# A change to a kernel

A Trainium2 kernel in Tile for eight cores. Each change is traced through the code before it is run; then its result is given, and at the end why.

## The inputs

From the reference program:

~~~python
kernel_name = 'mk_cond_seq_d2_seqx_r4_20015c'
~~~

The reference program's inputs, by name, type and shape, before any split over the cores:

~~~text
x: bfloat16 [8, 512, 288]
cond_1152: bfloat16 [8, 288]
L0_cond_P: bfloat16 [288, 64]
L0_cond_W: bfloat16 [2016, 288]
L0_cond_b: bfloat16 [2016]
L1_cond_w_adaln: bfloat16 [288, 1728]
L1_cond_b_adaln: bfloat16 [1728]
L1_cond_w_qkv: bfloat16 [288, 864]
L1_cond_b_qkv: bfloat16 [864]
L1_cond_w_proj: bfloat16 [288, 288]
L1_cond_b_proj: bfloat16 [288]
L1_cond_w_gate: bfloat16 [288, 4]
L1_cond_w1: bfloat16 [4, 288, 1152]
L1_cond_b1: bfloat16 [4, 1152]
L1_cond_w2: bfloat16 [4, 1152, 288]
L1_cond_b2: bfloat16 [4, 288]
~~~

## The kernel

This version passes the check below. Lines that stand in the diff are not repeated here, as marked.

~~~python
import numpy as np
from concourse import mybir
import concourse.bass as bass
F = mybir.dt.float32
BF = mybir.dt.bfloat16
H = mybir.dt.float16
I32 = mybir.dt.int32
A = mybir.AluOpType
AF = mybir.ActivationFunctionType
AX = mybir.AxisListType
# ... lines 11 to 62 stand in the diff
        SY.dma_start(out=wqkv[:], in_=ins["L1_cond_w_qkv"][:, :].rearrange("(k p) n -> p k n", p=96))
        bada_r = res.tile([18, 96], BF, name="bada_r")
# ... lines 65 to 77 stand in the diff
        bv_1 = res.tile([1, 288], BF, name="bv_1")
        SY.dma_start(out=bv_1[:], in_=bqkv[576:864].rearrange("(o f) -> o f", o=1))
        bp_1 = res.tile([1, 288], BF, name="bp_1")
        SY.dma_start(out=bp_1[:], in_=ins["L1_cond_b_proj"][:].rearrange("(o f) -> o f", o=1))
        wproj = res.tile([96, 3, 288], BF, name="wproj")
        SY.dma_start(out=wproj[:], in_=ins["L1_cond_w_proj"][:, :].rearrange("(k p) n -> p k n", p=96))
        wgate = res.tile([96, 3, 4], BF, name="wgate")
# ... lines 85 to 137 stand in the diff
                    T.transpose(out=wt_ps[:, k, 126 * t:126 * t + 126], in_=W_sb[:, t, 96 * k:96 * k + 96],
# ... lines 139 to 149 stand in the diff
                (rs,) = cc.sems
                inc = cc.remote_dma_broadcast_einops(vdram[:, :], vs[:], remote_sem=rs, rearrange="R S f -> S R f")
                cc.wait_inc(rs, inc, acquire=[vdram[:, :]])
            Au = p1.tile([64, 64], F, name="Au", bufs=1)
            V.memset(Au[:, 0:1], 0.0)
            G.indirect_dma_start(out=Au[:, 1:64], out_offset=None,
                                 in_=vdram[:, :].rearrange("r (f o) -> (r f) o", o=1),
                                 in_offset=bass.IndirectOffsetOnAxis(ap=idx[:, 0:1], axis=0),
                                 bounds_check=2015 - 62)
            g_ps = ps1.tile([64, 64], F, name="g_ps", tag="ch")
# ... lines 160 to 172 stand in the diff
            mm(gd_ps[:], lhsT=G_sb[:], rhs=X[:], start=True, stop=True)
            Msb = p1.tile([64, 64], F, name="Msb", bufs=2)
# ... lines 175 to 272 stand in the diff
            e0 = p1.tile([64, 64], F, name="e0", bufs=1)
            o0 = p1.tile([64, 64], F, name="o0", bufs=1)
            QQ = p1.tile([64, 128], F, name="QQ", bufs=1)
# ... lines 276 to 337 stand in the diff
            T.transpose(out=bt_ps[:], in_=bada_r[:], identity=identb[0:18, 0:18])
            badaT = p1.tile([96, 18], F, name="badaT", bufs=1)
            S.copy(badaT[:], bt_ps[:])
            mc_ps = ps1.tile([96, 18], F, name="mc_ps", tag="mi")
            for v6 in (0, 1, 3, 4):
                for m in range(3):
                    col = 288 * v6 + 96 * m
                    for k in range(3):
                        mm(mc_ps[:, 3 * v6 + m:3 * v6 + m + 1], lhsT=wada[:, k, col:col + 96], rhs=sO[:, k:k + 1],
                           start=(k == 0), stop=(k == 2))
            modc = res.tile([96, 18], F, name="modc")
            for lo_ in (0, 9):
                V.tensor_tensor(out=modc[:, lo_:lo_ + 6], in0=mc_ps[:, lo_:lo_ + 6], in1=badaT[:, lo_:lo_ + 6], op=A.add)
                V.tensor_scalar(out=modc[:, lo_ + 3:lo_ + 6], in0=modc[:, lo_ + 3:lo_ + 6], scalar1=1.0, scalar2=None, op0=A.add)
            gb = []
            for v6, nm in ((2, "gmsa"), (5, "gmlp")):
                gp = ps1.tile([128, 288], F, name="gp", tag="mi")
                for k in range(3):
                    mm(gp[:], lhsT=sOb[:, k, :], rhs=wada[:, k, 288 * v6:288 * v6 + 288], start=(k == 0), stop=False)
                mm(gp[:], lhsT=ones1[0:1, :], rhs=bada_1[0:1, 288 * v6:288 * v6 + 288], start=False, stop=True)
                gt = res.tile([128, 288], F, name=nm)
# ... lines 359 to 382 stand in the diff
            xh = pool.tile([128, 4, 288], H, name="xh")
# ... lines 384 to 400 stand in the diff
            q_sb = p2.tile([128, 4, 512], H, name="q_sb")
# ... lines 402 to 426 stand in the diff
                for i in range(2):
# ... lines 428 to 433 stand in the diff
                        for j in range(4):
                            sp = ps3.tile([128, 512], F, name="sp", tag="mx")
# ... lines 436 to 442 stand in the diff
                    V.tensor_tensor(out=qa[:], in0=mp[:], in1=q_sb[:, g, :], op=A.add)
                    return qa
                def exp_pass(g, qa):
                    op_ = ps3.tile([128, 4, 4, 20], F, name="op_", bufs=1)
                    for jp in range(2):
                        pts = []
                        for kc in range(4):
                            sT = ps3.tile([128, 2, 512], F, name="sT")
                            for jj in range(2):
                                j = 2 * jp + jj
                                mm(sT[:, jj, :], lhsT=k_sb[32 * j:32 * j + 19, g, 128 * kc:128 * kc + 128],
                                   rhs=qa[32 * j:32 * j + 19, :], start=True, stop=True)
                            pt = p3.tile([128, 2, 512], BF, name="pt", bufs=8)
                            S.activation(pt[:], sT[:], AF.Exp)
                            pts.append(pt)
                        for jj in range(2):
                            j = 2 * jp + jj
                            for qc in range(4):
                                for kc in range(4):
                                    mm(op_[:, qc, j, 0:19], lhsT=pts[kc][:, jj, 128 * qc:128 * qc + 128],
                                       rhs=va[:, kc, 4 * g + j, 0:19], start=(kc == 0), stop=(kc == 3))
                    rc = p3.tile([128, 4, 4, 1], F, name="rc")
                    V.reciprocal(rc[:], op_[:, :, :, 18:19])
# ... lines 466 to 476 stand in the diff
                for k in range(3):
                    tp = ps4.tile([96, 512], H, name="tp4")
                    for c in range(4):
                        T.transpose(out=tp[:, 128 * c:128 * c + 128], in_=on[:, c, 96 * k:96 * k + 96], identity=identh[:])
                    S.copy(oT[:, k, :], tp[:])
                for c in range(4):
                    pp = ps4.tile([128, 288], F, name="pp")
                    for k in range(3):
                        mm(pp[:], lhsT=oT[:, k, 128 * c:128 * c + 128], rhs=wpg[:, k, :], start=(k == 0), stop=False)
                    mm(pp[:], lhsT=ones1[0:1, :], rhs=bpg[:], start=False, stop=True)
# ... lines 487 to 499 stand in the diff
                V.max(out=mx[:, c, :], in_=lg[:, c, :])
            df = p5.tile([128, 4, 1], F, name="df")
            V.tensor_tensor(out=df[:], in0=mx[:, :, 0:1], in1=mx[:, :, 1:2], op=A.subtract)
            th = p5.tile([128, 4, 1], F, name="th")
            S.activation(th[:], df[:], AF.Tanh, scale=0.5)
            g1 = p5.tile([128, 4, 1], F, name="g1")
            g2 = p5.tile([128, 4, 1], F, name="g2")
            V.tensor_scalar(out=g1[:], in0=th[:], scalar1=0.5, scalar2=0.5, op0=A.mult, op1=A.add)
            V.tensor_scalar(out=g2[:], in0=th[:], scalar1=-0.5, scalar2=0.5, op0=A.mult, op1=A.add)
            m1 = p5.tile([128, 4, 4], F, name="m1")
            m2 = p5.tile([128, 4, 4], F, name="m2")
            cw = p5.tile([128, 4, 4], F, name="cw")
            bc4 = [128, 4, 4]
            V.tensor_tensor(out=m1[:], in0=lg[:, :, 0:4], in1=mx[:, :, 0:1].to_broadcast(bc4), op=A.is_ge)
            V.tensor_tensor(out=m2[:], in0=lg[:, :, 0:4], in1=mx[:, :, 1:2].to_broadcast(bc4), op=A.is_ge)
            V.tensor_tensor(out=m2[:], in0=m2[:], in1=m1[:], op=A.subtract)
            V.tensor_tensor(out=m1[:], in0=m1[:], in1=g1[:].to_broadcast(bc4), op=A.mult)
            V.tensor_tensor(out=m2[:], in0=m2[:], in1=g2[:].to_broadcast(bc4), op=A.mult)
            V.tensor_tensor(out=cw[:], in0=m1[:], in1=m2[:], op=A.add)
            cwb = p5.tile([128, 4, 4], BF, name="cwb")
            V.tensor_copy(cwb[:], cw[:])
            cwT_ps = ps5.tile([4, 512], BF, name="cwT_ps", tag="sm")
            for c in range(4):
                T.transpose(out=cwT_ps[:, 128 * c:128 * c + 128], in_=cwb[:, c, :], identity=identb[:])
            cwT = p5.tile([4, 512], BF, name="cwT")
            V.tensor_copy(cwT[:], cwT_ps[:])
            acc = p5.tile([128, 4, 288], F, name="acc")
            for c in range(4):
                bp = ps5.tile([128, 288], F, name="bp", tag="w2")
                mm(bp[:], lhsT=cwT[:, 128 * c:128 * c + 128], rhs=b2_sb[:], start=True, stop=True)
                V.tensor_copy(acc[:, c, :], bp[:])
            hid = p5.tile([128, 36, 512], BF, name="hid")
            for e in range(4):
# ... lines 533 to 540 stand in the diff
                        mm(ep[:], lhsT=hid[:, 9 * e + m, 128 * c:128 * c + 128], rhs=w2_sb[:, 9 * e + m, :],
                           start=(m == 0), stop=(m == 8))
                    V.scalar_tensor_tensor(out=acc[:, c, :], in0=ep[:], scalar=cw[:, c, e:e + 1], in1=acc[:, c, :],
                                           op0=A.mult, op1=A.add)
            for c in range(4):
                V.tensor_tensor(out=acc[:, c, :], in0=acc[:, c, :], in1=gmlp[:], op=A.mult)
                V.tensor_tensor(out=ysend[c][:], in0=acc[:, c, :], in1=x1[:, c, :], op=A.add)
        evs = [res.tile([128, 8, 288], BF, name=f"every{c}") for c in range(4)]
        with tc.collective(replica_groups=[list(range(8))], shared_outs=[t[:] for t in evs], sems=4) as cc:
            for c in range(4):
                cc.remote_dma_broadcast_einops(evs[c][:], ysend[c][:], remote_sem=cc.sems[c], repeat="R p f -> S p R f")
            for c in range(4):
                cc.wait_inc(cc.sems[c], 16, acquire=[evs[c][:]])
                SY.dma_start(out=outs[0][:, 128 * c:128 * c + 128, :].rearrange("r p n -> p r n"), in_=evs[c][:])
~~~

## The check

Each version is built for the chip and then run in the instruction-level simulator with its race detector on. The run must end, and the outputs must be finite and agree with the reference within bounds. A version can fail by a data race, a semaphore race, a deadlock, NaN or inf, wrong values, a read of memory that it has not written, or a refusal by the build. The simulator fills memory that was never written with NaN and refuses most reads of bytes that still belong to an earlier tile. Tile gives a tile its slot at its first write; tiles of one tag take their slots in the order in which the code first writes them, while other ready work may be reordered; a deadlock over slots is found when the kernel is built.

## Change 1, to the kernel above

~~~diff
--- before.py
+++ after.py
@@ -11,52 +11,50 @@
 PSUM = bass.MemoryType.PSUM
 C8 = ("core_a", "core_b", "hbm")
 NEWTON = 5
-SWEEPS = 12
-LOWP = 7
+PRE = 5
+N16 = 3
+N32 = 4
 SQ = 7
 def input_shard_spec():
     return {"x": (C8, None, None), "L0_cond_W": (C8, None), "L0_cond_b": (C8,)}
 def _consts():
-    c = np.zeros((128, 640), np.float32)
-    c[:, 0:128] = np.eye(128)
+    import ml_dtypes
     u = np.triu(np.ones((64, 64)), 1)
     e = np.eye(64)
-    c[:64, 128:192] = -u - 0.5 * e
-    c[:64, 192:256] = 3.0 * e
-    c[:64, 256:320] = -3.0 * e
-    c[:64, 320:384] = u
-    c[:64, 384:448] = -0.5 * u
-    c[:64, 448:512] = e / 24.0
+    c = np.concatenate([e, -u - 0.5 * e, -3.0 * e, u, -0.5 * u, e / 24.0], axis=1).astype(np.float32)
     i = np.arange(64)
     idx = i * (127 - i) // 2 - i
-    return c, idx.astype(np.int32).reshape(64, 1)
+    return np.eye(128).astype(ml_dtypes.bfloat16), c, idx.astype(np.int32).reshape(64, 1)
 def kernel(tc, ins, outs):
     nc = tc.nc
     V, S, T, G, SY = nc.vector, nc.scalar, nc.tensor, nc.gpsimd, nc.sync
-    cnp, idxnp = _consts()
+    inp_, cnp, idxnp = _consts()
+    ident_dram = nc.inline_tensor(inp_, name="kident")
     cdram = nc.inline_tensor(cnp, name="kconsts")
     idram = nc.inline_tensor(idxnp, name="kidx")
     mm = T.matmul
     x_in, cond_in = ins["x"], ins["cond_1152"]
     vdram = nc.dram_tensor("vflat", [8, 252], F, kind="Internal")
     with tc.tile_pool(name="res", bufs=1) as res, tc.tile_pool(name="wk", bufs=2) as wk:
+        cond_sb = res.tile([8, 288], BF, name="cond_sb")
+        S.dma_start(out=cond_sb[:], in_=cond_in[:, :])
+        identb = res.tile([128, 128], BF, name="identb")
+        SY.dma_start(out=identb[:], in_=ident_dram[:, :])
+        W_sb = res.tile([126, 2, 288], BF, name="W_sb")
+        S.dma_start(out=W_sb[:], in_=ins["L0_cond_W"][:, :].rearrange("(t p) c -> p t c", p=126))
         P_sb = res.tile([96, 3, 64], BF, name="P_sb")
         SY.dma_start(out=P_sb[:], in_=ins["L0_cond_P"][:, :].rearrange("(c p) d -> p c d", p=96))
-        cst = res.tile([128, 640], F, name="cst")
-        S.dma_start(out=cst[:], in_=cdram[:, :])
-        W_sb = res.tile([126, 2, 288], BF, name="W_sb")
-        SY.dma_start(out=W_sb[:], in_=ins["L0_cond_W"][:, :].rearrange("(t p) c -> p t c", p=126))
-        cond_sb = res.tile([8, 288], BF, name="cond_sb")
-        S.dma_start(out=cond_sb[:], in_=cond_in[:, :])
+        cst = res.tile([64, 384], F, name="cst")
+        SY.dma_start(out=cst[:], in_=cdram[:, :])
         bL0 = res.tile([1, 252], BF, name="bL0")
-        S.dma_start(out=bL0[:], in_=ins["L0_cond_b"][:].rearrange("(o f) -> o f", o=1))
+        SY.dma_start(out=bL0[:], in_=ins["L0_cond_b"][:].rearrange("(o f) -> o f", o=1))
         idx = res.tile([64, 1], I32, name="idx")
-        S.dma_start(out=idx[:], in_=idram[:, :])
+        SY.dma_start(out=idx[:], in_=idram[:, :])
         x_sb = res.tile([128, 4, 288], BF, name="x_sb")
         SY.dma_start(out=x_sb[:], in_=x_in[0].rearrange("(c p) n -> p c n", p=128))
         cown = res.tile([1, 288], BF, name="cown")
-        pid = SY.partition_id()
-        SY.dma_start(out=cown[:], in_=cond_in[bass.ds(pid, 1), :])
+        pid = G.partition_id()
+        G.dma_start(out=cown[:], in_=cond_in[bass.ds(pid, 1), :])
         wada = res.tile([96, 3, 1728], BF, name="wada")
         SY.dma_start(out=wada[:], in_=ins["L1_cond_w_adaln"][:, :].rearrange("(k p) n -> p k n", p=96))
         wqkv = res.tile([96, 3, 864], BF, name="wqkv")
@@ -65,13 +63,11 @@
         SY.dma_start(out=bada_r[:], in_=ins["L1_cond_b_adaln"][:].rearrange("(v p) -> v p", p=96))
         bada_1 = res.tile([1, 1728], BF, name="bada_1")
         SY.dma_start(out=bada_1[:], in_=ins["L1_cond_b_adaln"][:].rearrange("(o f) -> o f", o=1))
-        b1_r = res.tile([36, 128], BF, name="b1_r")
-        SY.dma_start(out=b1_r[:], in_=ins["L1_cond_b1"][:, :].rearrange("e (m p) -> (e m) p", p=128))
         bq_r = res.tile([4, 4, 32], BF, name="bq_r")
         bk_r = res.tile([4, 4, 32], BF, name="bk_r")
-        G.memset(bq_r[:], 0.0)
-        G.memset(bk_r[:], 0.0)
-        G.memset(bk_r[:, :, 18:19], 1.0)
+        V.memset(bq_r[:], 0.0)
+        V.memset(bk_r[:], 0.0)
+        V.memset(bk_r[:, :, 18:19], 1.0)
         bqkv = ins["L1_cond_b_qkv"]
         SY.dma_start(out=bq_r[:, :, 0:18], in_=bqkv[0:288].rearrange("(g j d) -> g j d", g=4, j=4))
         SY.dma_start(out=bk_r[:, :, 0:18], in_=bqkv[288:576].rearrange("(g j d) -> g j d", g=4, j=4))
@@ -85,53 +81,36 @@
         SY.dma_start(out=wgate[:], in_=ins["L1_cond_w_gate"][:, :].rearrange("(k p) n -> p k n", p=96))
         b2_sb = res.tile([4, 288], BF, name="b2_sb")
         SY.dma_start(out=b2_sb[:], in_=ins["L1_cond_b2"][:, :])
-        w1_sb = res.tile([96, 3, 4, 1152], BF, name="w1_sb")
+        w1_sb = res.tile([97, 3, 4, 1152], BF, name="w1_sb")
         w2_sb = res.tile([128, 36, 288], BF, name="w2_sb")
-        for e in range(4):
-            G.tensor_copy(w1_sb[0:1, 0, e, 0:1], wqkv[0:1, 0, 0:1])
-            G.tensor_copy(w2_sb[0:1, 9 * e, 0:1], wada[0:1, 0, 0:1])
-        for e in range(4):
-            SY.dma_start(out=w1_sb[:, :, e, :], in_=ins["L1_cond_w1"][e].rearrange("(k p) n -> p k n", p=96))
-        for e in range(4):
-            SY.dma_start(out=w2_sb[:, 9 * e:9 * e + 9, :], in_=ins["L1_cond_w2"][e].rearrange("(m p) n -> p m n", p=128))
-        identf = cst[:, 0:128]
         idf = cst[0:64, 0:64]
-        cmask = cst[0:64, 128:192]
-        id3 = cst[0:64, 192:256]
-        idm3 = cst[0:64, 256:320]
-        mU = cst[0:64, 320:384]
-        mL = cst[0:64, 384:448]
-        id24 = cst[0:64, 448:512]
-        identb = res.tile([128, 128], BF, name="identb")
-        V.tensor_copy(identb[:], identf)
-        identh = res.tile([128, 128], H, name="identh")
-        V.tensor_copy(identh[:], identf)
+        cmask = cst[0:64, 64:128]
+        idm3 = cst[0:64, 128:192]
+        mU = cst[0:64, 192:256]
+        mL = cst[0:64, 256:320]
+        id24 = cst[0:64, 320:384]
+        nhalf = res.tile([128, 4], F, name="nhalf")
+        V.memset(nhalf[:], -0.5)
         ones1 = res.tile([1, 128], BF, name="ones1")
         V.memset(ones1[:], 1.0)
-        nhalf = res.tile([128, 4], F, name="nhalf")
-        V.memset(nhalf[:], -0.5)
+        twos1 = res.tile([1, 8], BF, name="twos1")
+        V.memset(twos1[:], 2.0)
+        identh = res.tile([128, 128], H, name="identh")
+        V.tensor_copy(identh[:], identb[:])
+        wqk = res.tile([96, 3, 2, 16, 32], BF, name="wqk")
+        G.memset(wqk[:], 0.0)
         x_rot = res.tile([128, 4, 288], F, name="x_rot")
         with tc.tile_pool(name="p1", bufs=2) as p1, \
              tc.tile_pool(name="ps1", bufs=2, space=PSUM) as ps1:
-            def silu(rows, src_t, nm):
+            def stt(out, in0, sc_, in1, op1=A.add):
+                V.scalar_tensor_tensor(out=out, in0=in0, scalar=sc_, in1=in1, op0=A.mult, op1=op1)
+            def silu2(rows, src_t, nm):
                 th = p1.tile([rows, 288], F, name=nm + "th", bufs=1)
                 S.activation(th[:], src_t[:], AF.Tanh, scale=0.5)
-                h = p1.tile([rows, 288], F, name=nm + "h", bufs=1)
-                V.tensor_scalar(out=h[:], in0=th[:], scalar1=0.5, scalar2=0.5, op0=A.mult, op1=A.add)
-                o = p1.tile([rows, 288], F, name=nm + "o", bufs=1)
-                V.tensor_tensor(out=o[:], in0=h[:], in1=src_t[:], op=A.mult)
+                o = p1.tile([rows, 288], H, name=nm + "o", bufs=1)
+                V.scalar_tensor_tensor(out=o[:], in0=th[:], scalar=1.0, in1=src_t[:], op0=A.add, op1=A.mult)
                 return o
-            sc = silu(8, cond_sb, "sc")
-            hi = p1.tile([8, 288], BF, name="hi", bufs=1)
-            lo = p1.tile([8, 288], BF, name="lo", bufs=1)
-            G.tensor_copy(hi[:], sc[:])
-            G.tensor_tensor(out=lo[:], in0=sc[:], in1=hi[:], op=A.subtract)
-            sct_ps = ps1.tile([96, 3, 16], BF, name="sct_ps", tag="mi")
-            for k in range(3):
-                T.transpose(out=sct_ps[:, k, 0:8], in_=hi[:, 96 * k:96 * k + 96], identity=identb[0:8, 0:8])
-                T.transpose(out=sct_ps[:, k, 8:16], in_=lo[:, 96 * k:96 * k + 96], identity=identb[0:8, 0:8])
-            scT = p1.tile([96, 3, 16], BF, name="scT", bufs=1)
-            V.tensor_copy(scT[:], sct_ps[:])
+            sc = silu2(8, cond_sb, "sc")
             wt_ps = ps1.tile([96, 3, 256], BF, name="wt_ps", tag="mi")
             for k in range(3):
                 for t in range(2):
@@ -139,11 +118,15 @@
                                 identity=identb[0:126, 0:126])
             WT = p1.tile([96, 3, 252], BF, name="WT", bufs=1)
             S.copy(WT[:], wt_ps[:, :, 0:252])
+            sct_ps = ps1.tile([96, 3, 8], H, name="sct_ps", tag="mi")
+            for k in range(3):
+                T.transpose(out=sct_ps[:, k, :], in_=sc[:, 96 * k:96 * k + 96], identity=identh[0:8, 0:8])
+            scT = p1.tile([96, 3, 8], H, name="scT", bufs=1)
+            V.tensor_copy(scT[:], sct_ps[:])
             v_ps = ps1.tile([8, 252], F, name="v_ps", tag="mi")
             for k in range(3):
-                mm(v_ps[:], lhsT=scT[:, k, 0:8], rhs=WT[:, k, :], start=(k == 0), stop=False)
-                mm(v_ps[:], lhsT=scT[:, k, 8:16], rhs=WT[:, k, :], start=False, stop=False)
-            mm(v_ps[:], lhsT=ones1[0:1, 0:8], rhs=bL0[:], start=False, stop=True)
+                mm(v_ps[:], lhsT=scT[:, k, :], rhs=WT[:, k, :], start=(k == 0), stop=False)
+            mm(v_ps[:], lhsT=twos1[0:1, :], rhs=bL0[:], start=False, stop=True)
             vs = res.tile([8, 252], F, name="vs")
             S.copy(vs[:], v_ps[:])
             with tc.collective(replica_groups=[list(range(8))], shared_outs=[vdram[:, :]], sems=1) as cc:
@@ -160,13 +143,18 @@
             for c in range(3):
                 mm(g_ps[:], lhsT=P_sb[:, c, :], rhs=P_sb[:, c, :], start=(c == 0), stop=(c == 2))
             G_sb = p1.tile([64, 64], F, name="G_sb", bufs=1)
-            V.tensor_copy(G_sb[:], g_ps[:])
+            S.copy(G_sb[:], g_ps[:])
             junk = p1.tile([64, 64], F, name="junk")
             dg = p1.tile([64, 1], F, name="dg", bufs=1)
-            V.tensor_tensor_reduce(out=junk[:], in0=G_sb[:], in1=idf, op0=A.mult, op1=A.add,
+            V.tensor_tensor_reduce(out=junk[:], in0=g_ps[:], in1=idf, op0=A.mult, op1=A.add,
                                    scale=1.0, scalar=0.0, accum_out=dg[:])
             dsc = p1.tile([64, 1], F, name="dsc", bufs=1)
             G.tensor_tensor(out=dsc[:], in0=dg[:], in1=nhalf[0:64, 0:1], op=A.pow)
+            pt_ps = ps1.tile([64, 288], BF, name="pt_ps", tag="mi")
+            for c in range(3):
+                T.transpose(out=pt_ps[:, 96 * c:96 * c + 96], in_=P_sb[:, c, :], identity=identb[0:96, 0:96])
+            PT = p1.tile([64, 288], F, name="PT", bufs=1)
+            S.copy(PT[:], pt_ps[:])
             X = p1.tile([64, 64], F, name="X", bufs=2)
             V.tensor_scalar(out=X[:], in0=idf, scalar1=dsc[:, 0:1], scalar2=None, op0=A.mult)
             gd_ps = ps1.tile([64, 64], F, name="gd_ps", tag="ch")
@@ -175,98 +163,108 @@
             V.scalar_tensor_tensor(out=Msb[:], in0=gd_ps[:], scalar=dsc[:, 0:1], in1=idm3, op0=A.mult, op1=A.add)
             Cm = p1.tile([64, 64], F, name="Cm", bufs=2)
             V.tensor_tensor(out=Cm[:], in0=Msb[:], in1=cmask, op=A.mult)
-            X5T = p1.tile([64, 64], F, name="X5T", bufs=1)
-            for it in range(NEWTON):
-                last = it == NEWTON - 1
-                if last:
-                    xt_ps = ps1.tile([64, 64], F, name="xt_ps", tag="xp")
-                    mm(xt_ps[:], lhsT=X[:], rhs=Cm[:], start=True, stop=True)
-                    V.tensor_copy(X5T[:], xt_ps[:])
-                    break
-                t_ps = ps1.tile([64, 64], F, name="t_ps", tag="ch")
-                mm(t_ps[:], lhsT=id3, rhs=Cm[:], start=True, stop=False)
-                mm(t_ps[:], lhsT=Msb[:], rhs=Cm[:], start=False, stop=True)
-                x_ps = ps1.tile([64, 64], F, name="x_ps", tag="xp")
-                mm(x_ps[:], lhsT=Cm[:], rhs=X[:], start=True, stop=True)
-                Xn = p1.tile([64, 64], F, name="Xn", tag="X", bufs=2)
-                S.copy(Xn[:], x_ps[:])
-                T_sb = p1.tile([64, 64], F, name="T_sb", bufs=2)
-                V.tensor_copy(T_sb[:], t_ps[:])
-                m_ps = ps1.tile([64, 64], F, name="m_ps", tag="ch")
-                mm(m_ps[:], lhsT=id3, rhs=idm3, start=True, stop=False) if False else mm(m_ps[:], lhsT=idf, rhs=idm3, start=True, stop=False)
-                mm(m_ps[:], lhsT=Cm[:], rhs=T_sb[:], start=False, stop=True)
-                Cn = p1.tile([64, 64], F, name="Cn", tag="Cm", bufs=2)
-                V.tensor_tensor(out=Cn[:], in0=m_ps[:], in1=cmask, op=A.mult)
-                Mn = p1.tile([64, 64], F, name="Mn", tag="Msb", bufs=2)
-                S.copy(Mn[:], m_ps[:])
-                X, Cm, Msb = Xn, Cn, Mn
-            pt_ps = ps1.tile([64, 288], BF, name="pt_ps", tag="mi")
-            for c in range(3):
-                T.transpose(out=pt_ps[:, 96 * c:96 * c + 96], in_=P_sb[:, c, :], identity=identb[0:96, 0:96])
-            PT = p1.tile([64, 288], F, name="PT", bufs=1)
-            S.copy(PT[:], pt_ps[:])
-            WW = p1.tile([64, 128], F, name="WW", bufs=1)
-            w_ps = ps1.tile([64, 128], F, name="w_ps", tag="ch")
-            mm(w_ps[:, 0:64], lhsT=PT[:, 0:64], rhs=X5T[:], start=True, stop=True)
-            mm(w_ps[:, 64:128], lhsT=X5T[:], rhs=PT[:, 0:64], start=True, stop=True)
-            V.tensor_copy(WW[:], w_ps[:])
-            WWh = p1.tile([64, 128], H, name="WWh", bufs=1)
-            S.copy(WWh[:], w_ps[:])
-            ut_ps = ps1.tile([64, 288], F, name="ut_ps", tag="mi")
-            mm(ut_ps[:], lhsT=X5T[:], rhs=PT[:], start=True, stop=True)
-            UT = p1.tile([64, 288], F, name="UT", bufs=1)
-            S.copy(UT[:], ut_ps[:])
-            src = WW
-            v_ = None
-            for sw in range(SWEEPS):
-                if sw > 0:
-                    s_ps = ps1.tile([64, 128], F, name="s_ps", tag="ch")
-                    if sw <= LOWP:
-                        mm(s_ps[:], lhsT=identh[0:64, 0:64], rhs=WWh[:], start=True, stop=False)
+            def make_W(Xc, Cc, nm):
+                xt_ps = ps1.tile([64, 64], F, name=nm + "xt", tag="xp")
+                mm(xt_ps[:], lhsT=Xc[:], rhs=Cc[:], start=True, stop=True)
+                XT = p1.tile([64, 64], F, name=nm + "XT", bufs=1)
+                S.copy(XT[:], xt_ps[:])
+                w_ps = ps1.tile([64, 128], F, name=nm + "w", tag="xp")
+                mm(w_ps[:, 0:64], lhsT=PT[:, 0:64], rhs=XT[:], start=True, stop=True)
+                mm(w_ps[:, 64:128], lhsT=XT[:], rhs=PT[:, 0:64], start=True, stop=True)
+                WWh = p1.tile([64, 128], H, name=nm + "WWh", bufs=1)
+                S.copy(WWh[:], w_ps[:])
+                return XT, w_ps, WWh
+            state = {}
+            def sweep(lowin, lowout, WWt, last=False):
+                if not state:
+                    src = WWt
+                else:
+                    s_ps = ps1.tile([64, 128], F, name="s_ps", tag="sw")
+                    if lowin:
+                        mm(s_ps[:], lhsT=identh[0:64, 0:64], rhs=WWt[:], start=True, stop=False)
                     else:
-                        mm(s_ps[:], lhsT=idf, rhs=WW[:], start=True, stop=False)
+                        mm(s_ps[:], lhsT=idf, rhs=WWt[:], start=True, stop=False)
+                    Ln, Un = state["L"], state["U"]
                     mm(s_ps[:, 0:64], lhsT=Ln[:], rhs=Un[:], start=False, stop=False)
                     mm(s_ps[:, 64:128], lhsT=Un[:], rhs=Ln[:], start=False, stop=True)
                     src = s_ps
                 v_ = p1.tile([64, 1], F, name="v_", tag="v_")
-                junk = p1.tile([64, 64], F, name="junk2", tag="junk")
-                V.tensor_tensor_reduce(out=junk[:], in0=src[:, 0:64], in1=idf, op0=A.mult, op1=A.add,
+                jk = p1.tile([64, 64], F, name="junk2", tag="junk")
+                V.tensor_tensor_reduce(out=jk[:], in0=src[:, 0:64], in1=idf, op0=A.mult, op1=A.add,
                                        scale=0.5, scalar=-0.5, accum_out=v_[:])
-                if sw == SWEEPS - 1:
-                    break
+                state["v"] = v_
+                if last:
+                    return
                 hp = p1.tile([64, 1], F, name="hp", tag="hp")
                 V.tensor_scalar(out=hp[:], in0=v_[:], scalar1=-0.5, scalar2=v_[:, 0:1], op0=A.is_ge, op1=A.add)
                 rr = p1.tile([64, 1], F, name="rr", tag="rr")
                 V.reciprocal(rr[:], hp[:])
-                sdt = H if sw < LOWP else F
-                Un = p1.tile([64, 64], sdt, name="Un", tag="Un")
+                dt = H if lowout else F
+                Un = p1.tile([64, 64], dt, name="Un", tag="Un" + str(lowout))
                 V.tensor_tensor(out=Un[:], in0=src[:, 0:64], in1=mU, op=A.mult)
-                Ln = p1.tile([64, 64], sdt, name="Ln", tag="Ln")
+                Ln = p1.tile([64, 64], dt, name="Ln", tag="Ln" + str(lowout))
                 V.scalar_tensor_tensor(out=Ln[:], in0=src[:, 64:128], scalar=rr[:, 0:1], in1=mL, op0=A.mult, op1=A.mult)
+                state["L"], state["U"] = Ln, Un
+            for it in range(NEWTON):
+                if it == 2:
+                    _, _, WWa = make_W(X, Cm, "wa")
+                if it == NEWTON - 1:
+                    break
+                t_ps = ps1.tile([64, 64], F, name="t_ps", tag="ch")
+                mm(t_ps[:], lhsT=Msb[:], rhs=Cm[:], start=True, stop=True)
+                T_sb = p1.tile([64, 64], F, name="T_sb", bufs=2)
+                stt(T_sb[:], Cm[:], 3.0, t_ps[:])
+                m_ps = ps1.tile([64, 64], F, name="m_ps", tag="ch")
+                mm(m_ps[:], lhsT=idf, rhs=idm3, start=True, stop=False)
+                mm(m_ps[:], lhsT=Cm[:], rhs=T_sb[:], start=False, stop=True)
+                Cn = p1.tile([64, 64], F, name="Cn", tag="Cm", bufs=3)
+                V.tensor_tensor(out=Cn[:], in0=m_ps[:], in1=cmask, op=A.mult)
+                Mn = p1.tile([64, 64], F, name="Mn", tag="Msb", bufs=2)
+                S.copy(Mn[:], m_ps[:])
+                x_ps = ps1.tile([64, 64], F, name="x_ps", tag="xp")
+                mm(x_ps[:], lhsT=Cm[:], rhs=X[:], start=True, stop=True)
+                Xn = p1.tile([64, 64], F, name="Xn", tag="X", bufs=3)
+                S.copy(Xn[:], x_ps[:])
+                X, Cm, Msb = Xn, Cn, Mn
+            X5T, w_ps, WWh = make_W(X, Cm, "wb")
+            WW = p1.tile([64, 128], F, name="WW", bufs=1)
+            V.tensor_copy(WW[:], w_ps[:])
+            for i in range(PRE):
+                sweep(True, True, WWa)
+            for i in range(N16):
+                sweep(True, i < N16 - 1, WWh)
+            for i in range(N32):
+                sweep(False, False, WW, last=(i == N32 - 1))
+            v_ = state["v"]
             sg0 = p1.tile([64, 1], F, name="sg0", bufs=1)
             sg = p1.tile([64, 1], F, name="sg", bufs=1)
             V.tensor_scalar(out=sg0[:], in0=v_[:], scalar1=-0.5, scalar2=-2.0, op0=A.is_ge, op1=A.mult)
             V.tensor_scalar(out=sg[:], in0=sg0[:], scalar1=1.0, scalar2=None, op0=A.add)
             Am = p1.tile([64, 64], F, name="Am", bufs=1)
-            V.scalar_tensor_tensor(out=Am[:], in0=Au[:], scalar=1.0 / (1 << SQ), in1=mU, op0=A.mult, op1=A.mult)
-            at_ps = ps1.tile([64, 64], F, name="at_ps", tag="ex")
+            stt(Am[:], Au[:], 0.5 / (1 << SQ), mU, op1=A.mult)
+            V.tensor_copy(w1_sb[0:1, 0, :, 0:1], Au[0:1, 1:5].rearrange("p (e o) -> p e o", o=1))
+            V.tensor_copy(w2_sb[0:1, 0:36:9, 0:1], Au[0:1, 1:5].rearrange("p (e o) -> p e o", o=1))
+            for e in range(4):
+                SY.dma_start(out=w1_sb[0:96, :, e, :], in_=ins["L1_cond_w1"][e].rearrange("(k p) n -> p k n", p=96))
+            SY.dma_start(out=w1_sb[96:97, 2, :, :], in_=ins["L1_cond_b1"][:, :].rearrange("e (o h) -> o e h", o=1))
+            for e in range(4):
+                SY.dma_start(out=w2_sb[:, 9 * e:9 * e + 9, :], in_=ins["L1_cond_w2"][e].rearrange("(m p) n -> p m n", p=128))
+            at_ps = ps1.tile([64, 64], F, name="at_ps", tag="ex", bufs=1)
             T.transpose(out=at_ps[:], in_=Am[:], identity=idf)
             B = p1.tile([64, 64], F, name="B", bufs=1)
             nB = p1.tile([64, 64], F, name="nB", bufs=1)
             V.tensor_tensor(out=B[:], in0=Am[:], in1=at_ps[:], op=A.subtract)
             V.tensor_tensor(out=nB[:], in0=at_ps[:], in1=Am[:], op=A.subtract)
             B2 = p1.tile([64, 64], F, name="B2", bufs=1)
-            e_ps = ps1.tile([64, 128], F, name="e_ps0", tag="ex")
+            e_ps = ps1.tile([64, 128], F, name="e_ps0", tag="ex", bufs=1)
             mm(e_ps[:, 0:64], lhsT=nB[:], rhs=B[:], start=True, stop=True)
             S.copy(B2[:], e_ps[:, 0:64])
-            e_ps = ps1.tile([64, 128], F, name="e_ps1", tag="ex")
+            e_ps = ps1.tile([64, 128], F, name="e_ps1", tag="ex", bufs=1)
             mm(e_ps[:, 0:64], lhsT=B2[:], rhs=B[:], start=True, stop=True)
             mm(e_ps[:, 64:128], lhsT=B2[:], rhs=B2[:], start=True, stop=True)
             B34 = p1.tile([64, 128], F, name="B34", bufs=1)
             S.copy(B34[:], e_ps[:])
             B3, B4 = B34[:, 0:64], B34[:, 64:128]
-            def stt(out, in0, sc_, in1, op1=A.add):
-                V.scalar_tensor_tensor(out=out, in0=in0, scalar=sc_, in1=in1, op0=A.mult, op1=op1)
             q1 = p1.tile([64, 64], F, name="q1", bufs=1)
             qe = p1.tile([64, 64], F, name="qe", bufs=1)
             qo = p1.tile([64, 64], F, name="qo", bufs=1)
@@ -276,62 +274,33 @@
             LL = p1.tile([64, 128], F, name="LL", bufs=1)
             stt(q1[:], B2[:], 1.0 / 720, id24)
             stt(e0[:], B2[:], 0.5, idf)
+            stt(qo[:], B3, 120.0 / 5040, B[:])
             stt(qe[:], B4, 1.0 / 40320, q1[:])
-            stt(qo[:], B3, 120.0 / 5040, B[:])
-            stt(o0[:], B3, 1.0 / 6, B[:])
             stt(QQ[:, 0:64], qo[:], 1.0 / 120, qe[:])
             stt(QQ[:, 64:128], qo[:], -1.0 / 120, qe[:])
+            stt(o0[:], B3, 1.0 / 6, B[:])
             G.tensor_tensor(out=LL[:, 0:64], in0=e0[:], in1=o0[:], op=A.add)
             G.tensor_tensor(out=LL[:, 64:128], in0=e0[:], in1=o0[:], op=A.subtract)
-            e_ps = ps1.tile([64, 128], F, name="e_ps2", tag="ex")
+            e_ps = ps1.tile([64, 128], F, name="e_ps2", tag="ex", bufs=1)
             mm(e_ps[:], lhsT=B4, rhs=QQ[:], start=True, stop=True)
             RR = p1.tile([64, 128], F, name="RR", tag="RR")
             V.tensor_tensor(out=RR[:], in0=e_ps[:], in1=LL[:], op=A.add)
             for q in range(SQ):
-                e_ps = ps1.tile([64, 128], F, name="e_ps3", tag="ex")
+                e_ps = ps1.tile([64, 128], F, name="e_ps3", tag="ex", bufs=1)
                 mm(e_ps[:, 0:64], lhsT=RR[:, 64:128], rhs=RR[:, 0:64], start=True, stop=True)
                 mm(e_ps[:, 64:128], lhsT=RR[:, 0:64], rhs=RR[:, 64:128], start=True, stop=True)
                 if q == SQ - 1:
                     break
                 RR = p1.tile([64, 128], F, name="RRn", tag="RR")
                 S.copy(RR[:], e_ps[:])
-            FT = p1.tile([64, 64], H, name="FT", bufs=1)
+            FT = p1.tile([64, 64], F, name="FT", bufs=1)
             V.tensor_tensor(out=FT[:], in0=e_ps[:, 64:128], in1=idf, op=A.subtract)
-            Y0 = p1.tile([64, 512], H, name="Y0", bufs=1)
-            xT = p1.tile([96, 3, 512], BF, name="xT", bufs=1)
-            for k in range(3):
-                xt = ps1.tile([96, 512], BF, name="xt", tag="mi")
-                for c in range(4):
-                    T.transpose(out=xt[:, 128 * c:128 * c + 128], in_=x_sb[:, c, 96 * k:96 * k + 96], identity=identb[:])
-                S.copy(xT[:, k, :], xt[:])
-            y_ps = ps1.tile([64, 512], F, name="y_ps", tag="mi")
-            for k in range(3):
-                mm(y_ps[:], lhsT=P_sb[:, k, :], rhs=xT[:, k, :], start=(k == 0), stop=(k == 2))
-            S.copy(Y0[:], y_ps[:])
-            X5b = p1.tile([64, 64], H, name="X5b", bufs=1)
-            G.tensor_copy(X5b[:], X5T[:])
-            z_ps = ps1.tile([64, 512], F, name="z_ps", tag="mi")
-            mm(z_ps[:], lhsT=X5b[:], rhs=Y0[:], start=True, stop=True)
-            zT = p1.tile([64, 512], H, name="zT", bufs=1)
-            V.tensor_scalar(out=zT[:], in0=z_ps[:], scalar1=sg[:, 0:1], scalar2=None, op0=A.mult)
-            Vt = p1.tile([64, 288], H, name="Vt", bufs=1)
-            V.tensor_scalar(out=Vt[:], in0=UT[:], scalar1=sg[:, 0:1], scalar2=None, op0=A.mult)
-            fv_ps = ps1.tile([64, 288], F, name="fv_ps", tag="mi")
-            mm(fv_ps[:], lhsT=FT[:], rhs=Vt[:], start=True, stop=True)
-            FV = p1.tile([64, 288], H, name="FV", bufs=1)
-            V.tensor_copy(FV[:], fv_ps[:])
-            for c in range(4):
-                r_ps = ps1.tile([128, 288], F, name="r_ps", tag="ch")
-                mm(r_ps[:], lhsT=zT[:, 128 * c:128 * c + 128], rhs=FV[:], start=True, stop=True)
-                V.tensor_tensor(out=x_rot[:, c, :], in0=r_ps[:], in1=x_sb[:, c, :], op=A.add)
-            so = silu(1, cown, "so")
-            sob = p1.tile([1, 288], H, name="sob", bufs=1)
-            G.tensor_copy(sob[:], so[:])
+            so = silu2(1, cown, "so")
             so_ps = ps1.tile([96, 4], F, name="so_ps", tag="mi")
             for k in range(3):
-                mm(so_ps[:, k:k + 1], lhsT=sob[0:1, 96 * k:96 * k + 96], rhs=ones1[0:1, 0:1], start=True, stop=True)
+                mm(so_ps[:, k:k + 1], lhsT=so[0:1, 96 * k:96 * k + 96], rhs=ones1[0:1, 0:1], start=True, stop=True)
             sO = p1.tile([96, 3], H, name="sO", bufs=1)
-            S.copy(sO[:], so_ps[:, 0:3])
+            S.activation(sO[:], so_ps[:, 0:3], AF.Copy, scale=0.5)
             sOb = p1.tile([96, 3, 128], H, name="sOb", bufs=1)
             V.tensor_copy(sOb[:], sO[:].unsqueeze(2).to_broadcast([96, 3, 128]))
             bt_ps = ps1.tile([96, 18], BF, name="bt_ps", tag="mi")
@@ -359,24 +328,52 @@
                 S.copy(gt[:], gp[:])
                 gb.append(gt)
             gmsa, gmlp = gb
+            hd = 18.0 ** -0.5
+            bc_ps = ps1.tile([128, 8], BF, name="bc_ps", tag="mi")
+            T.transpose(out=bc_ps[:, 0:4], in_=bq_r[:].rearrange("g j d -> g (j d)"), identity=identb[0:4, 0:4])
+            T.transpose(out=bc_ps[:, 4:8], in_=bk_r[:].rearrange("g j d -> g (j d)"), identity=identb[0:4, 0:4])
+            bcol = res.tile([128, 8], F, name="bcol")
+            S.copy(bcol[:], bc_ps[:])
+            V.tensor_scalar(out=bcol[:, 0:4], in0=bcol[:, 0:4], scalar1=hd, scalar2=None, op0=A.mult)
+            for k in range(3):
+                G.tensor_copy(wqk[:, k, :, :, 0:18], wqkv[:, k, 0:576].rearrange("p (t h d) -> p t h d", t=2, h=16))
             wpg = res.tile([96, 3, 288], H, name="wpg")
             for k in range(3):
                 G.tensor_tensor(out=wpg[:, k, :], in0=wproj[:, k, :], in1=gmsa[0:96, :], op=A.mult)
             bpg = res.tile([1, 288], H, name="bpg")
             G.tensor_tensor(out=bpg[:], in0=bp_1[:], in1=gmsa[0:1, :], op=A.mult)
-            hd = 18.0 ** -0.5
-            bc_ps = ps1.tile([128, 44], BF, name="bc_ps", tag="mi")
-            T.transpose(out=bc_ps[:, 0:36], in_=b1_r[:], identity=identb[0:36, 0:36])
-            T.transpose(out=bc_ps[:, 36:40], in_=bq_r[:].rearrange("g j d -> g (j d)"), identity=identb[0:4, 0:4])
-            T.transpose(out=bc_ps[:, 40:44], in_=bk_r[:].rearrange("g j d -> g (j d)"), identity=identb[0:4, 0:4])
-            bcol = res.tile([128, 44], F, name="bcol")
-            S.copy(bcol[:], bc_ps[:])
-            V.tensor_scalar(out=bcol[:, 36:40], in0=bcol[:, 36:40], scalar1=hd, scalar2=None, op0=A.mult)
-            wqk = res.tile([96, 3, 2, 16, 32], BF, name="wqk")
-            G.memset(wqk[:], 0.0)
-            for k in range(3):
-                G.tensor_copy(wqk[:, k, :, :, 0:18], wqkv[:, k, 0:576].rearrange("p (t h d) -> p t h d", t=2, h=16))
-        def layernorm_T(src, scol, bcolumn, pool, psp, tag):
+            Y0 = p1.tile([64, 512], H, name="Y0", bufs=1)
+            xT = p1.tile([96, 3, 512], BF, name="xT", bufs=1)
+            for k in range(3):
+                xt = ps1.tile([96, 512], BF, name="xt", tag="mi")
+                for c in range(4):
+                    T.transpose(out=xt[:, 128 * c:128 * c + 128], in_=x_sb[:, c, 96 * k:96 * k + 96], identity=identb[:])
+                S.copy(xT[:, k, :], xt[:])
+            y_ps = ps1.tile([64, 512], F, name="y_ps", tag="mi")
+            for k in range(3):
+                mm(y_ps[:], lhsT=P_sb[:, k, :], rhs=xT[:, k, :], start=(k == 0), stop=(k == 2))
+            S.copy(Y0[:], y_ps[:])
+            X5b = p1.tile([64, 64], H, name="X5b", bufs=1)
+            S.copy(X5b[:], X5T[:])
+            z_ps = ps1.tile([64, 512], F, name="z_ps", tag="mi")
+            mm(z_ps[:], lhsT=X5b[:], rhs=Y0[:], start=True, stop=True)
+            zT = p1.tile([64, 512], H, name="zT", bufs=1)
+            S.copy(zT[:], z_ps[:])
+            ut_ps = ps1.tile([64, 288], F, name="ut_ps", tag="mi")
+            mm(ut_ps[:], lhsT=X5T[:], rhs=PT[:], start=True, stop=True)
+            UT = p1.tile([64, 288], H, name="UT", bufs=1)
+            S.copy(UT[:], ut_ps[:])
+            FTs = p1.tile([64, 64], H, name="FTs", bufs=1)
+            V.tensor_scalar(out=FTs[:], in0=FT[:], scalar1=sg[:, 0:1], scalar2=None, op0=A.mult)
+            fv_ps = ps1.tile([64, 288], F, name="fv_ps", tag="mi")
+            mm(fv_ps[:], lhsT=FTs[:], rhs=UT[:], start=True, stop=True)
+            FV = p1.tile([64, 288], H, name="FV", bufs=1)
+            V.tensor_scalar(out=FV[:], in0=fv_ps[:], scalar1=sg[:, 0:1], scalar2=None, op0=A.mult)
+            for c in range(4):
+                r_ps = ps1.tile([128, 288], F, name="r_ps", tag=("ch" if c < 2 else "xp"))
+                mm(r_ps[:], lhsT=zT[:, 128 * c:128 * c + 128], rhs=FV[:], start=True, stop=True)
+                V.tensor_tensor(out=x_rot[:, c, :], in0=r_ps[:], in1=x_sb[:, c, :], op=A.add)
+        def layernorm_T(src, scol, bcolumn, pool, psp, tag, aug=False):
             st = pool.tile([128, 4, 6], F, name="st")
             mv = pool.tile([128, 4, 2], F, name="mv")
             rs = pool.tile([128, 4], F, name="rs")
@@ -384,17 +381,23 @@
             for c in range(4):
                 V.bn_stats(out=st[:, c, :], in_=src[:, c, :])
                 V.bn_aggr(out=mv[:, c, :], in_=st[:, c, :])
-                G.tensor_scalar(out=rs[:, c:c + 1], in0=mv[:, c, 1:2], scalar1=1e-6, scalar2=None, op0=A.add)
+                V.tensor_scalar(out=rs[:, c:c + 1], in0=mv[:, c, 1:2], scalar1=1e-6, scalar2=None, op0=A.add)
                 G.tensor_tensor(out=rs[:, c:c + 1], in0=rs[:, c:c + 1], in1=nhalf[:, 0:1], op=A.pow)
                 V.tensor_scalar(out=xh[:, c, :], in0=src[:, c, :], scalar1=mv[:, c, 0:1], scalar2=rs[:, c:c + 1],
                                 op0=A.subtract, op1=A.mult)
-            hT = pool.tile([96, 3, 512], H, name="hT")
+            hT = pool.tile([97 if aug else 96, 3, 512], H, name="hT")
+            if aug:
+                G.memset(hT[96:97, 2, :], 1.0)
             for k in range(3):
                 tp = psp.tile([96, 512], H, name="tp", tag=tag)
                 for c in range(4):
                     T.transpose(out=tp[:, 128 * c:128 * c + 128], in_=xh[:, c, 96 * k:96 * k + 96], identity=identh[:])
-                S.activation(hT[:, k, :], tp[:], AF.Identity, scale=modc[:, scol + k:scol + k + 1],
-                             bias=modc[:, bcolumn + k:bcolumn + k + 1])
+                if k == 1:
+                    V.tensor_scalar(out=hT[0:96, k, :], in0=tp[:], scalar1=modc[:, scol + k:scol + k + 1],
+                                    scalar2=modc[:, bcolumn + k:bcolumn + k + 1], op0=A.mult, op1=A.add)
+                else:
+                    S.activation(hT[0:96, k, :], tp[:], AF.Identity, scale=modc[:, scol + k:scol + k + 1],
+                                 bias=modc[:, bcolumn + k:bcolumn + k + 1])
             return hT
         x1 = res.tile([128, 4, 288], F, name="x1")
         with tc.tile_pool(name="p2", bufs=1) as p2:
@@ -402,25 +405,6 @@
             k_sb = p2.tile([128, 4, 512], H, name="k_sb")
             va = p2.tile([128, 4, 16, 20], H, name="va")
             G.memset(va[:], 1.0)
-            with tc.tile_pool(name="ps2", bufs=2, space=PSUM) as ps2:
-                hT = layernorm_T(x_rot, 3, 0, p2, ps2, "tp")
-                for c in range(4):
-                    vp = ps2.tile([128, 288], F, name="vp")
-                    for k in range(3):
-                        mm(vp[:], lhsT=hT[:, k, 128 * c:128 * c + 128], rhs=wqkv[:, k, 576:864], start=(k == 0), stop=False)
-                    mm(vp[:], lhsT=ones1[0:1, :], rhs=bv_1[:], start=False, stop=True)
-                    V.tensor_copy(va[:, c, :, 0:18], vp[:].rearrange("p (h d) -> p h d", h=16))
-                for g in range(4):
-                    qp = ps2.tile([128, 512], F, name="qp", tag="qk")
-                    for k in range(3):
-                        mm(qp[:], lhsT=wqk[:, k, 0, 4 * g:4 * g + 4, :].rearrange("p j d -> p (j d)"), rhs=hT[:, k, :],
-                           start=(k == 0), stop=(k == 2))
-                    S.activation(q_sb[:, g, :], qp[:], AF.Identity, scale=hd, bias=bcol[:, 36 + g:37 + g])
-                    kp = ps2.tile([128, 512], F, name="kp", tag="qk")
-                    for k in range(3):
-                        mm(kp[:], lhsT=wqk[:, k, 1, 4 * g:4 * g + 4, :].rearrange("p j d -> p (j d)"), rhs=hT[:, k, :],
-                           start=(k == 0), stop=(k == 2))
-                    V.tensor_scalar(out=k_sb[:, g, :], in0=kp[:], scalar1=bcol[:, 40 + g:41 + g], scalar2=None, op0=A.add)
             on = p2.tile([128, 4, 288], H, name="on")
             with tc.tile_pool(name="ps3", bufs=2, space=PSUM) as ps3, tc.tile_pool(name="p3", bufs=2) as p3:
                 mts = []
@@ -428,6 +412,25 @@
                     mt = p2.tile([128, 4, 128], H, name=f"mt{i}")
                     G.memset(mt[:], 0.0)
                     mts.append(mt)
+                hT = layernorm_T(x_rot, 3, 0, p2, ps3, "mx")
+                def v_proj():
+                    for c in range(4):
+                        vp = ps3.tile([128, 288], F, name="vp", tag="mi", bufs=1)
+                        for k in range(3):
+                            mm(vp[:], lhsT=hT[:, k, 128 * c:128 * c + 128], rhs=wqkv[:, k, 576:864], start=(k == 0), stop=False)
+                        mm(vp[:], lhsT=ones1[0:1, :], rhs=bv_1[:], start=False, stop=True)
+                        S.copy(va[:, c, :, 0:18], vp[:].rearrange("p (h d) -> p h d", h=16))
+                def qk_proj(g):
+                    qp = ps3.tile([128, 512], F, name="qp", tag="mx")
+                    for k in range(3):
+                        mm(qp[:], lhsT=wqk[:, k, 0, 4 * g:4 * g + 4, :].rearrange("p j d -> p (j d)"), rhs=hT[:, k, :],
+                           start=(k == 0), stop=(k == 2))
+                    S.activation(q_sb[:, g, :], qp[:], AF.Identity, scale=hd, bias=bcol[:, g:g + 1])
+                    kp = ps3.tile([128, 512], F, name="kp", tag="mi", bufs=1)
+                    for k in range(3):
+                        mm(kp[:], lhsT=wqk[:, k, 1, 4 * g:4 * g + 4, :].rearrange("p j d -> p (j d)"), rhs=hT[:, k, :],
+                           start=(k == 0), stop=(k == 2))
+                    S.activation(k_sb[:, g, :], kp[:], AF.Identity, bias=bcol[:, 4 + g:5 + g])
                 def max_pass(g):
                     mt = mts[g % 2]
                     for qc in range(4):
@@ -436,7 +439,7 @@
                             mm(sp[:], lhsT=q_sb[32 * j:32 * j + 18, g, 128 * qc:128 * qc + 128],
                                rhs=k_sb[32 * j:32 * j + 18, g, :], start=True, stop=True)
                             V.tensor_reduce(out=mt[:, qc, 32 * j + 18:32 * j + 19], in_=sp[:], axis=AX.X, op=A.max, negate=True)
-                    mp = ps3.tile([128, 512], F, name="mp", bufs=1)
+                    mp = ps3.tile([128, 512], F, name="mp", tag="mi", bufs=1)
                     for qc in range(4):
                         mm(mp[:, 128 * qc:128 * qc + 128], lhsT=mt[:, qc, :], rhs=identh[:], start=True, stop=True)
                     qa = p3.tile([128, 512], H, name="qa")
@@ -466,11 +469,16 @@
                     for qc in range(4):
                         V.tensor_tensor(out=on[:, qc, 72 * g:72 * g + 72].rearrange("p (j d) -> p j d", j=4),
                                         in0=op_[:, qc, :, 0:18], in1=rc[:, qc, :, :].to_broadcast([128, 4, 18]), op=A.mult)
+                qk_proj(0)
                 qa_next = max_pass(0)
+                qk_proj(1)
+                v_proj()
                 for g in range(4):
                     qa_cur = qa_next
                     if g < 3:
                         qa_next = max_pass(g + 1)
+                    if g < 2:
+                        qk_proj(g + 2)
                     exp_pass(g, qa_cur)
             with tc.tile_pool(name="ps4", bufs=2, space=PSUM) as ps4:
                 oT = p2.tile([96, 3, 512], H, name="oT")
@@ -487,13 +495,13 @@
                     V.tensor_tensor(out=x1[:, c, :], in0=pp[:], in1=x_rot[:, c, :], op=A.add)
         ysend = [res.tile([128, 288], BF, name=f"ysend{c}") for c in range(4)]
         with tc.tile_pool(name="p5", bufs=1) as p5, tc.tile_pool(name="ps5", bufs=2, space=PSUM) as ps5:
-            hT2 = layernorm_T(x1, 12, 9, p5, ps5, "sm")
+            hT2 = layernorm_T(x1, 12, 9, p5, ps5, "sm", aug=True)
             lg = p5.tile([128, 4, 8], F, name="lg")
             V.memset(lg[:], -1e30)
             lg_ps = ps5.tile([128, 4, 4], F, name="lg_ps", tag="sm")
             for c in range(4):
                 for k in range(3):
-                    mm(lg_ps[:, c, :], lhsT=hT2[:, k, 128 * c:128 * c + 128], rhs=wgate[:, k, :], start=(k == 0), stop=(k == 2))
+                    mm(lg_ps[:, c, :], lhsT=hT2[0:96, k, 128 * c:128 * c + 128], rhs=wgate[:, k, :], start=(k == 0), stop=(k == 2))
             V.tensor_copy(lg[:, :, 0:4], lg_ps[:])
             mx = p5.tile([128, 4, 8], F, name="mx")
             for c in range(4):
@@ -533,8 +541,9 @@
                 for m in range(9):
                     hp_ = ps5.tile([128, 512], F, name="hp_", bufs=3)
                     for k in range(3):
-                        mm(hp_[:], lhsT=w1_sb[:, k, e, 128 * m:128 * m + 128], rhs=hT2[:, k, :], start=(k == 0), stop=(k == 2))
-                    S.activation(hid[:, 9 * e + m, :], hp_[:], AF.Gelu_apprx_tanh, bias=bcol[:, 9 * e + m:9 * e + m + 1])
+                        kr = 97 if k == 2 else 96
+                        mm(hp_[:], lhsT=w1_sb[0:kr, k, e, 128 * m:128 * m + 128], rhs=hT2[0:kr, k, :], start=(k == 0), stop=(k == 2))
+                    S.activation(hid[:, 9 * e + m, :], hp_[:], AF.Gelu_apprx_tanh)
                 for c in range(4):
                     ep = ps5.tile([128, 288], F, name="ep", tag="w2")
                     for m in range(9):
~~~

### Trace

1. The hunks in diff order.
 - Constants: `cst` goes from [128,640] to [64,384], and `identb` is loaded as BF from `kident`. `SWEEPS`/`LOWP` become `PRE=5`, `N16=3`, `N32=4`.
 - Loads: reordered over S/SY. `cown` goes through G, and `b1_r` is dropped.
 - Weights: `w1_sb` gets 97 partitions. Its DMAs and those of `w2_sb` move after the exchange, behind marker writes taken from `Au`.
 - `silu2`: gives twice silu in H. `scT` is [96,3,8] H, and `twos1` is new.
 - Gram and Newton: `make_W` uses PSUM tag `xp`. `sweep` uses new PSUM tag `sw`, with SBUF tags `UnTrue`/`UnFalse` and the like. `Cn` and `Xn` take `bufs=3`.
 - Exponential: tag `ex` gets `bufs=1`.
 - Rotation: sign factors move to `FTs` and `FV`, and the block moves later. `r_ps` uses `ch`/`xp`.
 - Layernorm: `aug` row 96, with k=1 on V.
 - Attention: the `ps2` pool is gone. Projections use `ps3` tags `mx` and `mi`.
 - MoE: 97-row contraction for k=2, and the bias operand is removed.

2. Constant slices. The concatenation is six 64-column blocks: `idf` 0:64, `cmask` 64:128, `idm3` 128:192, `mU` 192:256, `mL` 256:320, `id24` 320:384. They match the array order and total 384. `id3` is no longer read: t is now `stt(T_sb, Cm, 3.0, t_ps)`, which is 3C+MᵀC as before. Closed by that line.

3. Factor two. `silu2` computes (tanh+1)·x = 2·silu. The bias is multiplied by `twos1` = 2.0, so `v_ps` is twice the old value. `Am` uses `0.5 / (1 << SQ)`, which restores it. For `so`, `S.activation(sO, ..., scale=0.5)` restores it. No value fault here.

4. Sweeps. The first call finds `state` empty, so `src` is `WWa` in SBUF. Calls 2 to 5 read `WWa` with H factors. N16 calls 6 and 7 write H, and call 8 reads H and writes F (`i < N16 - 1` false at i=2). N32 calls 9 to 12 use `WW` and F factors, and call 12 returns after `v_`. That makes twelve in all, the old SWEEPS count. Each matmul pair in one group has matching lhsT/rhs dtypes. Whether five sweeps on the X of Newton step 2 converge within bounds cannot be settled on paper. Those sweeps only seed the sign iteration, and the last seven use the final W.

5. PSUM of `ps1`: does it still fit? The pool is `tc.tile_pool(name="ps1", bufs=2, space=PSUM)`. A tag owns `bufs` slots, sized to its largest tile and padded to a bank. In the passing code:
 - `mi` 2 (largest tile is `y_ps`, [64,512] F, 2048 B)
 - `ch` 2
 - `xp` 2
 - `ex` 2
 
 That is 8, exactly the eight 2 KiB banks per partition that the Trainium skill's PSUM page gives.

 In the new code:
 - `mi` 2: `wt_ps`, `sct_ps`, `y_ps` and others, none with `bufs`.
 - `ch` 2: `g_ps`, `gd_ps`, `t_ps`, `m_ps`, two `r_ps`, none with `bufs`.
 - `xp` 2: `nm + "xt"`, `nm + "w"`, `x_ps`, two `r_ps`, none with `bufs`.
 - `sw`: `s_ps = ps1.tile([64, 128], F, name="s_ps", tag="sw")`, no `bufs`, so 2.
 - `ex` 1: every use now carries `bufs=1`.
 
 The sum is 2+2+2+2+1 = 9 banks.

6. Can the ninth bank be excused? Is any tile small enough to share? `s_ps` is 512 B, but PSUM slots are padded to one bank, so two `sw` slots take two banks. Is a tag missing from the new code? `ch` is live in `t_ps`, `xp` in `make_W`, `mi` in `gp` and `mc_ps`, and `ex` in `at_ps`. All belong to the same pool and scope. Does another pool overlap? No other PSUM pool is open there, so 9 is the figure for `ps1` alone. 9 × 2048 = 18432 B against 16384 B. The suspicion stands: the pool does not fit.

7. The same count for the other PSUM pools.
 - `ps3`: `sT` [128,2,512] F is 4096 B, 2 banks × 2 = 4; `mx` 2, `mi` 1 (`vp`, `kp`, `mp` all `bufs=1`), `op_` 1. Total 8, which fits.
 - `ps4`: `tp4` 2 + `pp` 2 = 4.
 - `ps5`: `sm` 2 + `w2` 2 + `hp_` 3 = 7.
 
 Only `ps1` is over.

8. Unequal `bufs` within a tag. `X` and `Cm` are created with `bufs=2`, and `Xn` and `Cn` with tag `X`/`Cm` and `bufs=3`. How the builder resolves this is not known, so nothing is rested on it. With either count each old X and Cm is read by its own iteration's matmuls (Cm also by its `stt`, and both by `make_W` at it=2) and then released, so no wait cycle arises.

9. Row 96. `hT[96:97, 2, :]` is set by `G.memset` and read only in `hT2[0:kr, k, :]` with kr=97 at k=2. `w1_sb[96:97, 2, :, :]` is written by the b1 DMA, shape [1,4,1152]. Gate matmuls use `hT2[0:96, ...]`. For k=0,1 row 96 is never read. The bias enters once, as ones × b1, and the activation has dropped it. Closed.

10. Marker writes. `w2_sb[0:1, 0:36:9, 0:1]` is [1,4,1], as is the viewed `Au[0:1, 1:5]`, which the indirect DMA fills. The later loads overwrite those elements, ordered as write after write. Closed by Tile's tracking of tile accesses.

11. Projections. For g=0, `qk_proj(0)` precedes `max_pass(0)`, and `qk_proj(1)` and `v_proj` precede `exp_pass(0)`. In the loop at g=0, `max_pass(1)` uses group 1, then `qk_proj(2)`. At g=1, `max_pass(2)`, then `qk_proj(3)`. At g=2, `max_pass(3)`. Every group is written before it is read. `bcol` is now 8 columns, with q at 0:4 and k at 4:8, matching `bcol[:, g:g + 1]` and `bcol[:, 4 + g:5 + g]`.

12. Signs. `FTs` scales rows k of FT by sg, `fv_ps` sums FT[k,m]·sg[k]·UT[k], and `FV` scales row m by sg. The old form put sg on zT's row m and on Vt's row k, so the product is the same.

13. Weighing. The arithmetic, ordering and row-96 changes close. The nine-bank demand of `ps1` does not: it needs no particular schedule and is met at slot placement, before any run. `ex` was cut by one bank while `sw` added two. The forecast is a build refusal for lack of PSUM space.

Verdict before the run: the build refuses it (chance of passing: 6 in 100).

### Result

The version was refused by the build.

~~~text
AssertionError: In a pool, same tags must have the same bufs, align_bytes and offset, but bufs 3 != 2 or align_bytes 32 != 32 or offset None != None for Cm
~~~

## Trying a fix

The message compares two buffer counts for tag `Cm`: 3 from `Cn`, which takes `tag="Cm", bufs=3`, and 2 from `Cm`, whose tag is its own name with `bufs=2`. Change 1 raised `Cn` and left the opening tile alone. Step 8 saw the unequal counts but rested nothing on them. `X` with 2 and `Xn` with 3 is the same slip, not yet reached because `Cn` is created first. A repair must give each tag one count; 3 keeps what the change wanted. The nine PSUM banks of steps 5 and 6 are a separate fault behind this one: `mi` 2, `ch` 2, `xp` 2, `sw` 2, `ex` 1. One slot for `sw` costs a single edit, since `s_ps` is its only tile and successive sweeps depend on each other.

~~~diff
--- before.py
+++ after.py
@@ -156,5 +156,5 @@
             PT = p1.tile([64, 288], F, name="PT", bufs=1)
             S.copy(PT[:], pt_ps[:])
-            X = p1.tile([64, 64], F, name="X", bufs=2)
+            X = p1.tile([64, 64], F, name="X", bufs=3)
             V.tensor_scalar(out=X[:], in0=idf, scalar1=dsc[:, 0:1], scalar2=None, op0=A.mult)
             gd_ps = ps1.tile([64, 64], F, name="gd_ps", tag="ch")
@@ -162,5 +162,5 @@
             Msb = p1.tile([64, 64], F, name="Msb", bufs=2)
             V.scalar_tensor_tensor(out=Msb[:], in0=gd_ps[:], scalar=dsc[:, 0:1], in1=idm3, op0=A.mult, op1=A.add)
-            Cm = p1.tile([64, 64], F, name="Cm", bufs=2)
+            Cm = p1.tile([64, 64], F, name="Cm", bufs=3)
             V.tensor_tensor(out=Cm[:], in0=Msb[:], in1=cmask, op=A.mult)
             def make_W(Xc, Cc, nm):
@@ -180,5 +180,5 @@
                     src = WWt
                 else:
-                    s_ps = ps1.tile([64, 128], F, name="s_ps", tag="sw")
+                    s_ps = ps1.tile([64, 128], F, name="s_ps", tag="sw", bufs=1)
                     if lowin:
                         mm(s_ps[:], lhsT=identh[0:64, 0:64], rhs=WWt[:], start=True, stop=False)
~~~

Tags `X` and `Cm` then carry 3 everywhere, and `ps1` takes 2+2+2+1+1 = 8 banks. With one `sw` slot, the next `s_ps` waits for the readers of the previous one: the reduction, `Un` and `Ln`. None of them needs the next `s_ps`, so no wait cycle forms. The two third SBUF slots add 512 bytes per partition. The remaining risk is a hidden build fault elsewhere or the accuracy of five sweeps on the early `WWa`; both look moderate. Chance of passing: 84 in 100.

The patched version passed the check.

The pass confirms that agreeing counts on `X` and `Cm` cure the refusal, with the change's 3 slots kept. One slot for `sw` gives up an overlap: the identity matmul of the next sweep can no longer begin before the last readers of the previous `s_ps`. Taking the bank from `xp` or `ch` instead would need `bufs=1` on every tile of that tag. No run tested the `sw` hunk alone, and the patched version was not run on a chip.

## Why change 1 failed

The rule comes from the message: within a pool, tiles of one tag must agree in bufs, align_bytes and offset. A tile without `tag=` uses its own name as its tag, which is how `Cm` and `Cn` come to share one. Before the change `Cn` and `Xn` carried `bufs=2`, like the tiles that open their tags.

The second rule is the PSUM page's limit of eight banks per partition, against which `ps1` asked for nine. Before the change it asked for exactly eight. That nine would have been refused by itself is likely but not run.

On a chip. The build refuses this version, so no program exists and nothing reaches a chip.

The trace in hindsight. The forecast of a refusal by the build was right, but for a cause other than the one reported: steps 5, 6 and 13 rest it on the banks of `ps1`. Their count recounts correctly, and the patched version brings it to eight, so it is a likely second fault.

Step 8 had the real lines but set them aside: "How the builder resolves this is not known, so nothing is rested on it". The message settles that doubt: differing bufs under one tag are refused. Step 13's weighing omitted that open item. Step 4 left the convergence open; the patched version keeps those sweeps and passed the check.

To carry over. When a change alters `bufs`, `align_bytes` or the offset of a tile that shares a tag, compare it with every other tile of that tag in the pool, including a tile that has the tag only by its name; and when it adds a PSUM tag, recount the banks of the pool, together with those of any other PSUM pool open there, against eight.
